# A change to a kernel

A Trainium2 kernel in raw Bass. Each change is traced through the code before it is run; then its result is given, and at the end why.

## The inputs

From the reference program:

~~~python
kernel_name = 'mk_macaron_d1_jaxref_r8_d968ab'
_drawn_inputs = setup_inputs
def setup_inputs(seed: int=0):
    np.random.seed(seed)
    _w = jnp.asarray
    def _L0_attn_setup():
        import jax, jax.numpy as jnp
        import numpy as np
        D_MODEL = 128
        N_HEADS = 4
        N_KV_HEADS = 2
        HEAD_DIM = D_MODEL // N_HEADS
        N_REP = N_HEADS // N_KV_HEADS
        EPS_RMS = 1e-06
        EPS_NORM = 1e-12
        def _rmsnorm(x, w):
            var = jnp.mean(jnp.square(x), axis=-1, keepdims=True)
            return x * jax.lax.rsqrt(var + EPS_RMS) * w
        def _l2norm(x):
            n = jnp.sqrt(jnp.sum(jnp.square(x), axis=-1, keepdims=True))
            return x / jnp.maximum(n, EPS_NORM)
        key = jax.random.key(seed)
        ks = jax.random.split(key, 8)
        B, L = (2, 512)
        s = 0.02
        return {'x': jax.random.normal(ks[0], (B, L, D_MODEL), dtype=jnp.float32), 'norm_w': jnp.ones((D_MODEL,), dtype=jnp.float32), 'Wq': jax.random.normal(ks[1], (D_MODEL, N_HEADS * HEAD_DIM), dtype=jnp.float32) * s, 'Wk': jax.random.normal(ks[2], (D_MODEL, N_KV_HEADS * HEAD_DIM), dtype=jnp.float32) * s, 'Wv': jax.random.normal(ks[3], (D_MODEL, N_KV_HEADS * HEAD_DIM), dtype=jnp.float32) * s, 'Wo': jax.random.normal(ks[4], (N_HEADS * HEAD_DIM, D_MODEL), dtype=jnp.float32) * s, 'gate': jnp.asarray(0.1, dtype=jnp.float32), 'log_temperature': jnp.asarray(np.log(10.0), dtype=jnp.float32)}
    _L0_attn_in = _L0_attn_setup()
    def _L0_ffn_setup():
        import jax, jax.numpy as jnp
        import numpy as np
        DIM = 128
        HIDDEN = 384
        SCALE = 1.0 / 127.0
        def _dequant(w_int, dtype):
            return w_int.astype(dtype) * jnp.asarray(SCALE, dtype)
        key = jax.random.key(seed)
        k_x, k_g, k_u, k_d = jax.random.split(key, 4)
        x = jax.random.normal(k_x, (4, 256, DIM), dtype=jnp.float32)
        w_gate = jax.random.randint(k_g, (HIDDEN, DIM), -127, 128, dtype=jnp.int32)
        w_up = jax.random.randint(k_u, (HIDDEN, DIM), -127, 128, dtype=jnp.int32)
        w_down = jax.random.randint(k_d, (DIM, HIDDEN), -127, 128, dtype=jnp.int32)
        return {'x': x, 'w_gate': w_gate, 'w_up': w_up, 'w_down': w_down}
    _L0_ffn_in = _L0_ffn_setup()
    _d = {'L0_attn_x': _L0_attn_in['x'], 'L0_attn_norm_w': _L0_attn_in['norm_w'], 'L0_attn_Wq': _L0_attn_in['Wq'], 'L0_attn_Wk': _L0_attn_in['Wk'], 'L0_attn_Wv': _L0_attn_in['Wv'], 'L0_attn_Wo': _L0_attn_in['Wo'], 'L0_attn_gate': _L0_attn_in['gate'], 'L0_attn_log_temperature': _L0_attn_in['log_temperature'], 'L0_ffn_w_gate': _L0_ffn_in['w_gate'], 'L0_ffn_w_up': _L0_ffn_in['w_up'], 'L0_ffn_w_down': _L0_ffn_in['w_down']}
    _x0 = _d['L0_attn_x']
    _d['L0_attn_x'] = jax.random.normal(jax.random.fold_in(jax.random.key(seed), 1), (8, 1024, 128), dtype=_x0.dtype)
    del _x0
    return _d
def setup_inputs(seed=0):
    import zlib
    import numpy as np
    out = dict(_drawn_inputs(seed))
    spreads = {'L0_attn_norm_w': (1.0, 0.6)}
    factors = {'L0_attn_Wq': 64.0, 'L0_attn_Wk': 64.0, 'L0_attn_Wv': 64.0, 'L0_attn_Wo': 64.0}
    for name, (base, spread) in spreads.items():
        noise = np.random.default_rng([zlib.crc32(name.encode()), seed]).standard_normal(out[name].shape)
        drawn = base * np.exp(spread * noise) if base else spread * noise
        out[name] = jnp.asarray(drawn.astype(out[name].dtype))
    for name, factor in factors.items():
        out[name] = (out[name] * factor).astype(out[name].dtype)
    return out
~~~

## The kernel

This version passes the check below. Parts that the changes do not touch are left out, as marked.

~~~python
import concourse.bass as bass
from concourse import mybir
from contextlib import ExitStack
dt = mybir.dt
ALU = mybir.AluOpType
ACT = mybir.ActivationFunctionType
AXX = mybir.AxisListType.X
def macaron_kernel(nc, x, norm_w, wq, wk, wv, wo, gate, log_temp, w_gate, w_up, w_down, out):
    f32, f16, bf16, i32 = dt.float32, dt.float16, dt.bfloat16, dt.int32
    P = 128
    B, L, D = x.shape
    HID = w_gate.shape[0]
    NJ = HID // P
    DQ, DK = wq.shape[1], wk.shape[1]
    HD = 32
    NH, NKV = DQ // HD, DK // HD
    NQK = NH + NKV
    TPC = 4
    CH = TPC * P
    NT = B * L // P
    NC = NT // TPC
    TPB = L // P
    QCS = L // CH
    LN_EPS, RMS_EPS, L2_MIN = 1e-5, 1e-6, 1e-12
    QSCALE = 64.0
    HOT = 32.0
# ... lines 27 to 30 left out
    with ctx:
        def sb(name, shape, d=f32):
            return ctx.enter_context(nc.sbuf_tensor(name, shape, d))
        def sem(name):
            return ctx.enter_context(nc.semaphore(name))
        X = sb("X", [P, NT, D])
        ident16 = sb("ident16", [P, P], f16)
        ident32 = sb("ident32", [P, P])
        causal = sb("causal", [P, P], bf16)
# ... lines 40 to 42 left out
        one = sb("one", [P, TPC])
# ... lines 44 to 51 left out
        NQKV = DQ + 2 * DK
# ... lines 53 to 60 left out
        hotflag = sb("hotflag", [1, 1], i32)
# ... lines 62 to 65 left out
        k_exp = sb("k_exp", [P, 1])
# ... lines 67 to 69 left out
        bns = sb("bns", [P, TPC, 6])
# ... lines 71 to 78 left out
        SG = sb("SG", [P, NJ, CH])
# ... lines 80 to 85 stand in the diff
        AXT = [sb(f"AXT{i}", [P, 2, CH], f16) for i in range(2)]
# ... lines 87 to 91 left out
        SS2 = sb("SS", [P, 2, TPC, NQK])
        R2 = sb("R", [P, 2, TPC, NQK])
        RT = sb("RT", [P, 2, TPC, NQK])
        SS = [SS2[:, i, :, :] for i in range(2)]
        R = [R2[:, i, :, :] for i in range(2)]
        QN = [sb(f"QN{i}", [P, TPC, NQK, HD]) for i in range(2)]
        ST = [sb(f"ST{i}", [P, NQK, TPC, 4, HD], f16) for i in range(2)]
        QKT = [sb(f"QKT{i}", [P, QCS, NQK, CH], f16) for i in range(2)]
# ... lines 100 to 109 left out
        ps = ctx.enter_context(nc.psum_tensor("ps", [P, 8, CH], f32))
        bank = [ps[:, 2 * i:2 * i + 2, :] for i in range(4)]
        G, U = ps[:, 0:NJ, :], ps[:, NJ:2 * NJ, :]
        XP = bank[3][:, 0, :]
        DN = bank[3][:, 1, :].rearrange("p (t d) -> p t d", t=TPC)
        SCORES = bank[0:2]
        PVD = bank[2][:, :, :]
# ... lines 117 to 124 stand in the diff
            "res", "out", "wd")]
        (a_stat, a_rstd, a_coef, a_xn, a_y, a_xh, a_xl, a_sq, a_ss, a_inv, a_qn, a_hi, a_h2, a_lo, a_full,
         a_free, a_cp, a_s, a_exp, a_pv, a_pvc, a_rd, a_on, a_oh, a_ol, a_mx, a_last) = [sem("a_" + n) for n in (
            "stat", "rstd", "coef", "xn", "y", "xh", "xl", "sq", "ss", "inv", "qn", "hi", "h2", "lo",
            "full", "free", "cp", "s", "exp", "pv", "pvc", "rd", "on", "oh", "ol", "mx", "last")]
        d_x, d_t, d_u = [[sem(f"{n}{i}") for i in range(2)] for n in ("d_x", "d_t", "d_u")]
        block = ctx.enter_context(nc.Block())
        def drive(eng, step, n, head, tail):
            for i in range(head):
                step(i, i)
            with eng.Fori(0, (n - head - tail) // 2) as it:
                for u in range(2):
# ... lines 137 to 159 stand in the diff
        def tile(c, t):
            if isinstance(c, int):
                return X[:, c * TPC + t, :]
            return X[:, bass.ds(c * TPC + t, 1), :].rearrange("p t d -> p (t d)")
        def o_norm(e, m, first=False):
# ... lines 165 to 172 left out
            e.activation(OH[:, :], ON[:, :], ACT.Copy).then_inc(a_oh, 1)
# ... lines 174 to 180 stand in the diff
                g = c + NC * ph
# ... lines 182 to 220 left out
            early = [[(op, 0) for op in stages], [(op, 1) for op in stages]]
            if ph:
                early = [[(op, c) for c in range(4) for op in stages], [(x_lo, 0)]]
# ... lines 224 to 226 left out
                return
# ... lines 228 to 235 stand in the diff
                if k >= 2 or ph:
                    e.wait_ge(s_xn, g - 1)
                e.tensor_tensor(RS[k % 2][:, :], MV[k % 2][:, :, 1], eps_ln[:, :], ALU.add)\
                    .then_inc(s_rstd, 1)
                e.tensor_tensor(NM[k % 2][:, :], MV[k % 2][:, :, 0], minus[:, :], ALU.mult)\
                    .then_inc(s_rstd, 1)
                e.wait_ge(s_rstd, 4 * g + 2)
                e.tensor_tensor(RS[k % 2][:, :], RS[k % 2][:, :], nhalf[:, 0:TPC], ALU.pow)\
                    .then_inc(s_rstd, 1)
                e.wait_ge(s_rstd, 4 * g + 3)
                e.tensor_tensor(NB[k % 2][:, :], NM[k % 2][:, :], RS[k % 2][:, :], ALU.mult)\
                    .then_inc(s_rstd, 1)
            def h_lo(k, c):
                e.wait_ge(s_hh, c + NC * ph + 1)
                e.tensor_tensor(HL[k % 2][:, :, :], H[k % 2][:, NW:, :], HH[k % 2][:, :, :],
                                ALU.subtract).then_inc(s_hl, 1)
            early = [[(rstd, 0), (rstd, 1)]]
            if ph:
                early += [[(rstd, 2), (rstd, 3)]]
            if when is not None:
# ... lines 256 to 263 stand in the diff
                if k >= 2 or ph:
                    e.wait_ge(s_xp, g - 1)
                for t in range(TPC):
                    i = e.activation(XN[k % 2][:, t, :], tile(c, t), ACT.Identity,
                                     bias=NB[k % 2][:, t:t + 1], scale=RS[k % 2][:, t:t + 1])
                i.then_inc(s_xn, 1)
            def x_hi(k, c):
                g = c + NC * ph
                e.wait_ge(s_xp, g + 1)
                if k >= 2 or ph:
                    e.wait_ge(s_up, g - 1)
                e.activation(XT[k % 2][:, 0, :], XP, ACT.Copy).then_inc(s_xh, 1)
            def silu(k, c):
# ... lines 277 to 281 left out
            def h_hi(k, c):
                e.wait_ge(s_h, c + NC * ph + 1)
                e.activation(HH[k % 2][:, :, :], H[k % 2][:, NW:, :], ACT.Copy).then_inc(s_hh, 1)
# ... lines 285 to 290 stand in the diff
            if when is not None:
# ... lines 292 to 300 stand in the diff
                if k >= 1 or ph:
# ... lines 302 to 312 left out
            def gate_(k, c):
# ... lines 314 to 349 left out
            def last_wo(k, c):
# ... lines 351 to 353 left out
            early = [(x_t, 0)]
            if ph:
                early += [(x_t, 1)]
            if when is not None:
# ... lines 358 to 364 stand in the diff
                    i_ = e.matmul(dst[:, t * P:(t + 1) * P], o_[:, t * P:(t + 1) * P],
                                  QKVO[:, wp, NQKV:], start=a == 0, stop=a == 2)
            return i_
        groups = [(qc, i) for qc in range(QCS) for i in range(TPC * (qc + 1))]
        NG = len(groups)
        G0 = TPC
# ... lines 371 to 376 stand in the diff
            return [("m", half, h, t, kb) for h in range(NH) for t in range(TPC)
                    for kb in range(half + 1)]
        def bank_uses(shift):
# ... lines 380 to 382 left out
            def uses_in(k, g):
# ... lines 384 to 386 left out
            seq = [(None, u) for u in planned(FIRST) + planned(LATE)] + \
                  [(k, u) for k in range(B) for g in range(NG) for u in uses_in(k, g)]
            reads = {a_cp: 0, a_free: 0}
            USE = {}
            for n, (k, u) in enumerate(seq):
                s = a_cp if u[0] == "qkv" else a_free
                reads[s] += 1
                USE[k, u] = (n, s, reads[s])
# ... lines 395 to 415 stand in the diff
                G = b * NG + g
# ... lines 417 to 421 left out
                for h in range(2):
                    o = SCORES[hp][:, h, 0:n]
                    i_ = e.matmul(o, QKT[k % 2][:, i // TPC, NH + hp, i % TPC * P:(i % TPC + 1) * P],
                                  QKT[k % 2][:, qc, 2 * hp + h, CH - n:CH], start=True, stop=True)
                if diag:
                    for h in range(2):
                        i_ = e.matmul(SCORES[hp][:, h, 0:P], ident16[:, :], causal[:, :], start=False,
                                      stop=True, skip_group_check=True)
                i_.then_inc(a_s, 1)
            def weigh(k, b, g):
# ... lines 432 to 438 left out
                done = i >= TPC * qc
# ... lines 440 to 445 left out
                for h in range(NH):
                    i_ = e.matmul(PVD[HD * h:HD * h + HD, 1, CH - n:CH], ones32[:, :],
                                  PT[g % 2][:, h, 0:n], start=i == 0, stop=done,
                                  skip_group_check=True)
                i_.then_inc(a_pv, 1)
# ... lines 451 to 458 stand in the diff
                    else:
                        await_read(e, pk, b + (pk - k), pu)
                if u[0] == "qkv":
                    half = u[1]
                    e.wait_ge(d_x[half], rb * 16 + 16)
# ... lines 464 to 470 stand in the diff
                    half, h, t, kb = u[1:]
                    if (h, t, kb) == (0, 0, 0):
# ... lines 473 to 495 stand in the diff
                        scores(k, b, g + 1, 0)
                        scores(k, b, g + 1, 1)
                    elif k + 1 < B:
                        scores(k + 1, b + 1, 0, 0)
                        scores(k + 1, b + 1, 0, 1)
                    weigh(k, b, g)
                    if k == 0 and g == 0:
                        for u in late:
                            use(None, None, u)
                    if k == B - 1 and g == 6:
                        await_read(e, B - 2, B - 2, ("wo", 0))
                        ffn_pe(e, 1, 0, 0)
                    for u in uses_in(k, g):
                        use(k, b, u)
            drive(e, step, B, 1, 3)
            for i in (1, 0):
# ... lines 512 to 518 stand in the diff
                for hp in range(2):
# ... lines 520 to 524 left out
            def x_hi(m, half):
                e.wait_ge(a_xn, m + 1)
                if m is not half:
                    e.wait_ge(d_x[half], (m - half) * 8)
                e.activation(AS[half][:, 0, :, :], AN[half][:, :, :], ACT.Copy).then_inc(a_xh, 1)
            def qkv_out(kk, m, k, b, half):
                for c in range(2):
                    src = await_full(e, k, b, ("qkv", half, c))
                    t0 = half * TPC + 2 * c
                    e.activation(V[kk % 2][:, t0:t0 + 2, :], src.rearrange("p (t n) -> p t n", t=2),
                                 ACT.Copy).then_inc(a_cp, 1)
                await_read(e, k, b, ("qkv", half, 1))
                t0 = half * TPC
                if not (isinstance(m, int) and m < 1):
                    e.wait_ge(a_ss, 2 * m - 1)
                e.activation(SQ[:, :, :], V[kk % 2][:, t0:t0 + TPC, 0:DQ + DK], ACT.Square)\
                    .then_inc(a_sq, 1)
            def stack_hi(m, half):
                e.wait_ge(a_qn, m + 1)
                if not (isinstance(m, int) and m < 2):
                    e.wait_ge((d_u if shift else d_t)[half], (m - half) * 8)
                e.activation(ST[half][:, :, :, 0, :].rearrange("p h t d -> p t h d"),
                             QN[half][:, :, :, :], ACT.Copy).then_inc(a_hi, 1)
            def pv_out(m, G, first=False):
                e.wait_ge(a_pv, G)
                if not first:
                    e.wait_ge(a_on, m)
# ... lines 552 to 563 stand in the diff
                m0 = 2 * (b + 1)
                for g in range(NG):
# ... lines 566 to 588 left out
                    if k + 2 < B and g in (9, 10):
                        x_hi(m0 + 2 + (g == 10), int(g == 10))
            drive(e, step, B, 1, 3)
# ... lines 592 to 597 stand in the diff
                e.tensor_tensor(rv[half][:, :], AMV[half][:, :, 1], eps_ln[:, :], ALU.add).then_inc(a_coef, 1)
                e.wait_ge(a_coef, 5 * m + 1)
                e.tensor_tensor(RMS[half][:, :], rv[half][:, :], eps_rms[:, :], ALU.mult).then_inc(a_coef, 1)
# ... lines 601 to 606 stand in the diff
                e.tensor_tensor(B1[half][:, :], rv[half][:, :], AMV[half][:, :, 0], ALU.mult).then_inc(a_coef, 1)
            def x_lo(m, half):
# ... lines 609 to 611 left out
            def stack_lo(m, half):
# ... lines 613 to 615 left out
                                ST[half][:, 0:NH, :, 0, :], ALU.subtract)
# ... lines 617 to 623 stand in the diff
            rstds(2, 0)
# ... lines 625 to 627 left out
            def step(k, b):
                m0 = 2 * (b + 1)
                nxt = k + 1 < B
                later = k + 2 < B
                if later:
                    rstds(m0 + 2, 0)
                if k >= 1:
                    o_lo(e, b * 2 - 1)
                if not nxt:
                    ffn_pool(e, 1, 0)
                    ffn_pool(e, 1, 1)
                if later:
                    rstds(m0 + 3, 1)
                if nxt:
                    stack_lo(m0, 0)
                    stack_lo(m0 + 1, 1)
                o_lo(e, b * 2)
                if later:
                    x_lo(m0 + 2, 0)
                    x_lo(m0 + 3, 1)
# ... lines 648 to 675 stand in the diff
                for t in range(TPC):
# ... lines 677 to 679 left out
            def sums(m, half):
                e.wait_ge(a_sq, m + 1)
                e.tensor_reduce(SS[half][:, :, :], SQ[:, :, :].rearrange("p t (h d) -> p t h d", d=HD),
                                AXX, ALU.add).then_inc(a_ss, 1)
# ... lines 684 to 706 stand in the diff
                e.tensor_tensor(
                    QN[half][:, :, :, :],
                    V[kk % 2][:, t0:t0 + TPC, 0:DQ + DK].rearrange("p t (h d) -> p t h d", d=HD),
                    R[half][:, :, :].unsqueeze(3).to_broadcast([P, TPC, NQK, HD]), ALU.mult)\
# ... lines 711 to 717 stand in the diff
            def rows(m, k, b, half):
# ... lines 719 to 733 left out
            def wo_out(k, b, u, c):
# ... lines 735 to 750 stand in the diff
                rows(half, None, None, half)
# ... lines 752 to 755 left out
            def step(k, b):
                m0 = (b + 1) * 2
# ... lines 758 to 765 left out
                if later:
                    stats(m0 + 3, m0 + 3, 1)
# ... lines 768 to 779 stand in the diff
                    stack_hi2(m0, 0)
# ... lines 781 to 791 left out
                if later:
                    add_norm(m0 + 2, m0 + 2, 0)
                    add_norm(m0 + 3, m0 + 3, 1)
# ... lines 795 to 814 stand in the diff
                            transpose=True).then_inc(done, 16)
            def qk(m):
# ... lines 817 to 820 left out
                stack(m, NQK, d_t[m % 2])
# ... lines 822 to 835 stand in the diff
            e.dma_start(X[:, 0:TPC, :], xt[:, 0:TPC, :]).then_inc(s_xin[0], 16)
            e.dma_start(w_int[:, 0:NJ, :], w_gate.rearrange("(j p) d -> p j d", p=P)).then_inc(s_w, 16)
            e.dma_start(w_int[:, NJ:2 * NJ, :], w_up.rearrange("(j p) d -> p j d", p=P))\
                .then_inc(s_w, 16)
            e.dma_start(w_int[:, 2 * NJ:3 * NJ, :], w_down.rearrange("d (j p) -> d j p", p=P))\
                .then_inc(s_w, 16)
            e.dma_start(X[:, TPC:2 * TPC, :], xt[:, TPC:2 * TPC, :]).then_inc(s_xin[1], 16)
            for c in range(2, NC):
# ... lines 844 to 851 stand in the diff
                    .then_inc(s_out, 16)
            e.wait_ge(s_out, NC * 16)
        @block.gpsimd
        def _(e):
# ... lines 856 to 872 left out
            e.affine_select(out=causal[:, :], in_=causal[:, :], compare_op=ALU.is_ge, fill=MASKED,
                            base=0, pattern=[[1, P]], channel_multiplier=-1).then_inc(s_const, 1)
            ffn_pool(e, 0, 0)
# ... lines 876 to 884 stand in the diff
        def _(e):
            e.dma_start(qkvo[:, 0:DQ], wq).then_inc(s_wo_in, 16)
            e.dma_start(qkvo[:, DQ:DQ + DK], wk).then_inc(s_wo_in, 16)
# ... lines 888 to 890 left out
            e.dma_start(gate_t[:, :], bass.AP(gate.tensor, 0, on_all)).then_inc(s_wo_in, 16)
            e.dma_start(lt_t[:, :], bass.AP(log_temp.tensor, 0, on_all)).then_inc(s_wo_in, 16)
# ... lines 893 to 898 stand in the diff
                lo, hi = 8 * r, min(8 * r + 8, 6 * NJ)
# ... lines 900 to 908 stand in the diff
            n = [0]
            def link(i):
                n[0] += 1
                i.then_inc(s_one, 1)
                e.wait_ge(s_one, n[0])
# ... lines 914 to 920 left out
            e.wait_ge(s_wo_in, 7 * 16)
            link(e.tensor_scalar(qkvo[:, 0:NQKV], qkvo[:, 0:NQKV], normw[:, 0:1], None, ALU.mult))
# ... lines 923 to 928 stand in the diff
            link(e.tensor_scalar(m4[:, 2:3].bitcast(i32), m4[:, 1:2].bitcast(i32), 0x7f800000, None,
# ... lines 930 to 951 left out
            e.wait_ge(s_wpe, 6)
# ... lines 953 to 958 stand in the diff
                link(e.tensor_tensor(QKVO[:, 1, :], qkvo[:, :], QKVO[:, 0, :], ALU.subtract))
                link(e.tensor_scalar(k_lim[:, :], ipw[:, 2:3], ipw[:, 2:3], None, ALU.mult))
# ... lines 961 to 977 stand in the diff
            e.wait_ge(s_const, 2)
            e.wait_ge(s_wprep, 1)
            e.matmul(bank[0][0:4, 0, 0:P], colmax[:, :], ident32[:, :], is_transpose=True,
                     start=True, stop=True).then_inc(s_wpe, 1)
# ... lines 982 to 987 stand in the diff
                dst = w_bank[r].bitcast(f16)
# ... lines 989 to 992 left out
            e.matmul(bank[1][0:1, 1, 0:P], lomax[:, :], ident32[:, :], is_transpose=True,
                     start=True, stop=True).then_inc(s_wpe, 1)
            ffn_pe(e, 0, 0, 0)
# ... lines 996 to 1010 stand in the diff
def kernel(**inputs):
# ... lines 1012 to 1016 left out
    for name in _INS:
# ... lines 1018 to 1021 left out
        args.append(nc.dram_tensor(f"in_{name}", a.shape, mybir.dt.from_np(a.dtype),
                                   kind="ExternalInput").ap())
    shape = arrays["in_L0_attn_x"].shape
    args.append(nc.dram_tensor("result", shape, mybir.dt.float32, kind="ExternalOutput").ap())
# ... lines 1026 to 1028 left out
~~~

## The check

Each version is built for the chip and then run in the instruction-level simulator with its race detector on. The run must end, and the outputs must be finite and agree with the reference within bounds. A version can fail by a data race, a semaphore race, a deadlock, NaN or inf, wrong values, a read of memory that it has not written, or a refusal by the build. The simulator fills memory that was never written with NaN and refuses most reads of bytes that still belong to an earlier tile.

## Change 1, to the kernel above

~~~diff
--- before.py
+++ after.py
@@ -80,6 +80,7 @@
         H = [sb(f"H{i}", [P, NJ, CH]) for i in range(2)]
         HH = [sb(f"HH{i}", [P, NJ - NW, CH], f16) for i in range(2)]
         HL = [sb(f"HL{i}", [P, NJ - NW, CH], f16) for i in range(2)]
+        abns = sb("abns", [P, TPC, 6])
         AMV = [sb(f"AMV{i}", [P, TPC, 2]) for i in range(2)]
         AN = [sb(f"AN{i}", [P, TPC, P]) for i in range(2)]
         AS = [sb(f"AS{i}", [P, 2, TPC, P], f16) for i in range(2)]
@@ -117,8 +118,8 @@
         MB = [bank[3][:, i, :] for i in range(2)]
         w_bank = [bank[2][:, 0, :], bank[2][:, 1, :], bank[0][:, 1, :]]
         s_xin = [sem(f"s_xin{i}") for i in range(2)]
-        (s_w, s_wo_in, s_one, s_wready, s_wprep, s_wt, s_wpe, s_kact, s_const) = [sem("s_" + n) for n in (
-            "w", "wo_in", "one", "wready", "wprep", "wt", "wpe", "kact", "const")]
+        (s_w, s_wo_in, s_one, s_wready, s_wprep, s_wt, s_wpe, s_kact, s_const, s_hot) = [sem("s_" + n) for n in (
+            "w", "wo_in", "one", "wready", "wprep", "wt", "wpe", "kact", "const", "hot")]
         (s_stat, s_rstd, s_xn, s_xp, s_xh, s_xl, s_gate, s_up, s_silu, s_h, s_hh, s_hl, s_dn,
          s_res, s_out, s_wd) = [sem("s_" + n) for n in (
             "stat", "rstd", "xn", "xp", "xh", "xl", "gate", "up", "silu", "h", "hh", "hl", "dn",
@@ -137,23 +138,26 @@
                     step(head + u, it * 2 + (head + u))
             for i in range(n - tail, n):
                 step(i, i)
-        def pipeline(eng, ops, early=(), after={}):
+        def pipeline(eng, ops, early=(), after={}, end=0):
             lo, hi = min(o for o, _ in ops), max(o for o, _ in ops)
             first = 2 - lo
-            first += (NC - hi - first) % 2
+            last = NC - hi - end
+            first += (last - first) % 2
             def step(k, c):
                 for off, op in ops:
                     if 0 <= k + off < NC and (op, k + off) not in early:
                         op(k + off, c + off)
-            for i in range(-hi, first):
-                step(i, i)
-            with eng.Fori(0, (NC - hi - first) // 2) as it:
-                for u in range(2):
-                    step(first + u, it * 2 + (first + u))
-            for i in range(NC - hi, NC - lo):
+            def single(i):
                 step(i, i)
                 if i in after:
                     after[i]()
+            for i in range(-hi, first):
+                single(i)
+            with eng.Fori(0, (last - first) // 2) as it:
+                for u in range(2):
+                    step(first + u, it * 2 + (first + u))
+            for i in range(last, NC - lo):
+                single(i)
         def tiles(c):
             return X[:, bass.ds(c * TPC, TPC), :] if not isinstance(c, int) else \
                 X[:, c * TPC:(c + 1) * TPC, :]
@@ -174,7 +178,7 @@
         def o_lo(e, m):
             e.wait_ge(a_oh, m + 1)
             e.tensor_tensor(OL[:, :], ON[:, :], OH[:, :], ALU.subtract).then_inc(a_ol, 1)
-        def ffn_dve(e, ph, when=None, after={}):
+        def ffn_dve(e, ph, when=None, after={}, end=0):
             def stats(k, c):
                 if ph == 0:
                     e.wait_ge(s_xin[k % 2], (c - k % 2) * 8 + 16)
@@ -228,8 +232,8 @@
             early = sum(early, [])
             pipeline(e, [(0, hidden), (2, x_lo), (1, last_o_norm), (5, stats), (5, sums_there),
                          (0, last_wo_out), (-1, residual), (5, aggregate)],
-                     early, after)
-        def ffn_pool(e, ph, when=None, after={}):
+                     early, after, end)
+        def ffn_pool(e, ph, when=None, after={}, end=0):
             def rstd(k, c):
                 g = c + NC * ph
                 e.wait_ge(s_stat, 2 * g + 2)
@@ -256,8 +260,8 @@
                 for op, c in early[when]:
                     op(c, c)
                 return
-            pipeline(e, [(4, rstd), (0, h_lo)], sum(early, []), after)
-        def ffn_act(e, ph, when=None, after={}):
+            pipeline(e, [(4, rstd), (0, h_lo)], sum(early, []), after, end)
+        def ffn_act(e, ph, when=None, after={}, end=0, project_out=None):
             def normalise(k, c):
                 g = c + NC * ph
                 e.wait_ge(s_rstd, 4 * g + 4)
@@ -285,6 +289,9 @@
             def last_o_hi(k, c):
                 if ph and k == 0:
                     o_hi(e, 2 * B - 1)
+            def first_out(k, c):
+                if ph == 0 and k == NC - 1:
+                    project_out()
             early = [(normalise, 0)]
             if ph:
                 early += [(normalise, 1), (x_hi, 0), (normalise, 2)]
@@ -292,9 +299,10 @@
                 op, c = early[when]
                 op(c, c)
                 return
-            pipeline(e, [(0, silu), (2, x_hi), (0, last_o_hi), (3, normalise), (0, h_hi)],
-                     early, after)
-        def ffn_pe(e, ph, low, when=None):
+            pipeline(e, [(0, silu), (2, x_hi), (0, last_o_hi), (3, normalise), (0, first_out),
+                         (0, h_hi)],
+                     early, after, end)
+        def ffn_pe(e, ph, low, when=None, after={}):
             def x_t(k, c):
                 g = c + NC * ph
                 e.wait_ge(s_xn, g + 1)
@@ -358,7 +366,8 @@
                 op, c = early[when]
                 op(c, c)
                 return
-            pipeline(e, [(1, gate_), (-1, down), (1, up), (0, last_wo), (3, x_t)], early)
+            pipeline(e, [(1, gate_), (-1, down), (1, up), (0, last_wo), (3, x_t)], early,
+                     after)
         def project(e, dst):
             for t in range(TPC):
                 for a, (o_, wp) in enumerate([(OH, 0), (OL, 0), (OH, 1)]):
@@ -371,6 +380,7 @@
         USES = {0: [("qkv", 0, 0), ("qkv", 0, 1)], 1: [("qkv", 1, 0), ("qkv", 1, 1)],
                 3: [("wo", 1)], 8: [("rows", 0)], 10: [("wo", 0)], 11: [("rows", 1)]}
         MOVED = {0: [], 1: [], 3: USES[0], 4: USES[1]}
+        FIRST_BANKS = [XP] + [ps[:, i, :] for i in range(3)]
         FIRST = [("qkv", h, c) for h in range(2) for c in range(2)] + [("rows", 0)]
         LATE = [("rows", 1)]
         def row_uses(half):
@@ -395,21 +405,23 @@
             in_batch = [u for g in range(NG) for u in uses_in(1, g)]
             PER = {a_cp: sum(u[0] == "qkv" for u in in_batch),
                    a_free: sum(u[0] != "qkv" for u in in_batch), a_full: len(in_batch)}
+            def home(n):
+                return FIRST_BANKS[n] if n < 4 else MB[n % 2]
             def at_batch(s, k, b, v):
                 return v if k is None or isinstance(b, int) else v + (b - k) * PER[s]
             def await_full(e, k, b, u):
                 n = USE[k, u][0]
                 e.wait_ge(a_full, at_batch(a_full, k, b, n + 1))
-                return MB[n % 2]
+                return home(n)
             def await_read(e, k, b, u):
                 n, s, v = USE[k, u]
                 e.wait_ge(s, at_batch(s, k, b, v))
-            return uses_in, await_full, await_read, seq, USE
+            return uses_in, await_full, await_read, seq, USE, home
         def width(g):
             qc, i = groups[g]
             return CH - max(0, i - TPC * qc) * P
-        def att_pe(e, shift):
-            uses_in, _, await_read, seq, USE = bank_uses(shift)
+        def att_pe(e, shift, first_half=None):
+            uses_in, _, await_read, seq, USE, home = bank_uses(shift)
             def scores(k, b, g, hp):
                 qc, i = groups[g]
                 n = width(g)
@@ -451,8 +463,8 @@
             def use(k, b, u):
                 rb = 0 if k is None else b + 1 if u[0] != "wo" else b - u[1]
                 n = USE[k, u][0]
-                q = n % 2
-                if n >= 2:
+                dst = home(n)
+                if n >= 4:
                     pk, pu = seq[n - 2]
                     if k is None or isinstance(b, int):
                         await_read(e, pk, pk, pu)
@@ -464,7 +476,7 @@
                     for t in range(2):
                         tt = 2 * u[2] + t
                         for a, (xp, wp) in enumerate([(0, 0), (1, 0), (0, 1)]):
-                            i_ = e.matmul(MB[q][:, t * NQKV:(t + 1) * NQKV],
+                            i_ = e.matmul(dst[:, t * NQKV:(t + 1) * NQKV],
                                           AXT[half][:, xp, tt * P:(tt + 1) * P],
                                           QKVO[:, wp, 0:NQKV], start=a == 0, stop=a == 2)
                 elif u[0] == "m":
@@ -473,23 +485,33 @@
                         e.wait_ge(d_t[half], rb * 16 + 16)
                     kp = 0 if k is None else (k + 1) % 2
                     n_ = CH if kb < half else (t + 1) * P
-                    i_ = e.matmul(MB[q][:, 0:n_], QKT[kp][:, half, h, t * P:(t + 1) * P],
+                    i_ = e.matmul(dst[:, 0:n_], QKT[kp][:, half, h, t * P:(t + 1) * P],
                                   QKT[kp][:, kb, NH + h // 2, 0:n_], start=True, stop=True)
                     if kb == half:
-                        i_ = e.matmul(MB[q][:, t * P:(t + 1) * P], causal[:, :], ident16[:, :],
+                        i_ = e.matmul(dst[:, t * P:(t + 1) * P], causal[:, :], ident16[:, :],
                                       start=False, stop=True, skip_group_check=True)
                 else:
                     e.wait_ge(a_ol, rb * 2 + u[1] + 1)
                     if (k, u) == (B - 1, ("wo", 0)):
                         e.wait_ge(s_xl, NC + 1)
-                    i_ = project(e, MB[q])
+                    i_ = project(e, dst)
                 i_.then_inc(a_full, 1)
-            first = [u for k, u in seq if k is None and u[:2] != ("m", 1)]
-            late = [u for k, u in seq if k is None and u not in first]
-            for u in first:
-                use(None, None, u)
+            if first_half is not None:
+                e.wait_ge(s_silu, NC)
+                for c in range(2):
+                    use(None, None, ("qkv", first_half, c))
+                return
+            first = [u for k, u in seq if k is None and u[0] != "qkv" and u[:2] != ("m", 1)]
+            late = [u for k, u in seq if k is None and u[0] != "qkv" and u not in first]
+            e.wait_ge(a_cp, 4)
+            e.wait_ge(s_h, NC)
+            if shift:
+                e.wait_ge(s_res, NC)
+                for u in first:
+                    use(None, None, u)
             scores(0, 0, 0, 0)
             scores(0, 0, 0, 1)
+            e.wait_ge(s_res, NC)
             def step(k, b):
                 for g in range(NG):
                     if g + 1 < NG:
@@ -512,7 +534,7 @@
                 await_read(e, B - 1, B - 1, ("wo", i))
             ffn_pe(e, 1, 0, 1)
         def att_act(e, shift, first=None):
-            _, await_full, await_read, _, _ = bank_uses(shift)
+            _, await_full, await_read, _, _, _ = bank_uses(shift)
             def exps(k, b, g):
                 n = width(g)
                 G = b * NG + g
@@ -552,12 +574,14 @@
                 for i in range(2):
                     e.activation(PVS[:, i, :], PVD[:, i, :], ACT.Copy).then_inc(a_pvc, 1)
             if first is not None:
-                x_hi(first[1], first[1])
+                what, half = first
+                if what == "x_hi":
+                    x_hi(half, half)
+                elif what == "qkv_out":
+                    qkv_out(0, half, None, None, half)
+                else:
+                    stack_hi(half, half)
                 return
-            for half in range(2):
-                qkv_out(0, half, None, None, half)
-            stack_hi(0, 0)
-            stack_hi(1, 1)
             exps(0, 0, 0)
             HEAD = {5: 0, 6: 1, 7: 2, 9: 3}
             def step(k, b):
@@ -592,6 +616,9 @@
             pv_out(B * 2 - 1, B * NG)
         def att_pool(e, first=None):
             def rstds(m, half):
+                rstds_a(m, half)
+                rstds_b(m, half)
+            def rstds_a(m, half):
                 e.wait_ge(a_stat, 2 * m + 2)
                 if not (isinstance(m, int) and m < 2):
                     e.wait_ge(a_y, m - 1)
@@ -601,6 +628,7 @@
                 e.wait_ge(a_coef, 5 * m + 2)
                 e.tensor_tensor(RMS[half][:, :], RMS[half][:, :], AMV[half][:, :, 1], ALU.add)
                 e.tensor_tensor(rv[half][:, :], rv[half][:, :], nhalf[:, 0:TPC], ALU.pow).then_inc(a_coef, 1)
+            def rstds_b(m, half):
                 e.wait_ge(a_coef, 5 * m + 3)
                 e.tensor_tensor(RMS[half][:, :], RMS[half][:, :], nhalf[:, 0:TPC], ALU.pow).then_inc(a_rstd, 1)
                 e.tensor_tensor(A1[half][:, :], rv[half][:, :], one[:, :], ALU.add).then_inc(a_coef, 1)
@@ -617,7 +645,7 @@
                 e.tensor_tensor(ST[half][:, NH:NQK, :, 1, :], qn[:, NH:NQK, :, :],
                                 ST[half][:, NH:NQK, :, 0, :], ALU.subtract).then_inc(a_lo, 1)
             if first is not None:
-                {"rstds": rstds, "x_lo": x_lo}[first[0]](first[1], first[1])
+                {"rstds_a": rstds_a, "rstds_b": rstds_b, "x_lo": x_lo}[first[0]](first[1], first[1])
                 return
             stack_lo(0, 0)
             stack_lo(1, 1)
@@ -648,28 +676,29 @@
             drive(e, step, B, 1, 3)
             o_lo(e, B * 2 - 1)
         def att_dve(e, shift, first=None):
-            _, await_full, await_read, _, _ = bank_uses(shift)
+            _, await_full, await_read, _, _, _ = bank_uses(shift)
             def stats(m, c, half):
                 if not (isinstance(m, int) and m < 2):
                     e.wait_ge(a_coef, 5 * m - 5)
                 if not (isinstance(m, int) and m < 1):
                     e.wait_ge(a_stat, 2 * m)
                 for t in range(TPC):
-                    i = e.bn_stats(bns[:, t, :], tile(c, t))
+                    i = e.bn_stats(abns[:, t, :], tile(c, t))
                 i.then_inc(a_stat, 1)
                 e.wait_ge(a_stat, 2 * m + 1)
                 e.memset(bridge[:, :], 0.0)
                 for t in range(TPC):
-                    i = e.bn_aggr(AMV[half][:, t, :], bns[:, t, :])
+                    i = e.bn_aggr(AMV[half][:, t, :], abns[:, t, :])
                 i.then_inc(a_stat, 1)
-            def normalise(m, c, half):
+            def normalise(m, c, half, part=(0, TPC)):
                 e.wait_ge(a_rstd, m + 1)
                 if not (isinstance(m, int) and m < 2):
                     e.wait_ge(a_xl, m - 1)
-                for t in range(TPC):
+                for t in range(*part):
                     i = e.tensor_scalar(AN[half][:, t, :], tile(c, t), AMV[half][:, t, 0:1],
                                         RMS[half][:, t:t + 1], ALU.subtract, ALU.mult)
-                i.then_inc(a_xn, 1)
+                if part[1] == TPC:
+                    i.then_inc(a_xn, 1)
             def add_norm(m, c, half):
                 e.wait_ge(a_coef, 5 * m + 5)
                 e.wait_ge(a_xn, m + 1)
@@ -684,23 +713,20 @@
                 e.wait_ge(a_ss, 2 * m + 1)
                 e.tensor_scalar(SS[half][:, :, :], SS[half][:, :, :], 1.0 / (QSCALE * QSCALE), k_lim[:, 0:1],
                                 ALU.mult, ALU.max).then_inc(a_ss, 1)
-            def norms(b):
-                n = 10 * b
-                e.wait_ge(a_ss, 4 * b + 4)
-                e.tensor_scalar(R2[:, :, :, :].bitcast(i32), SS2[:, :, :, :].bitcast(i32), -0.5,
-                                float(0x5f3759df), ALU.mult, ALU.add).then_inc(a_inv, 1)
+            def norms(n, ss, lo, hi):
+                e.wait_ge(a_ss, ss)
+                S2, Y, T = SS2[:, lo:hi, :, :], R2[:, lo:hi, :, :], RT[:, lo:hi, :, :]
+                e.tensor_scalar(Y.bitcast(i32), S2.bitcast(i32), -0.5, float(0x5f3759df), ALU.mult,
+                                ALU.add).then_inc(a_inv, 1)
                 for r in range(3):
                     e.wait_ge(a_inv, n + 3 * r + 1)
-                    e.scalar_tensor_tensor(RT[:, :, :, :], R2[:, :, :, :], -0.5, SS2[:, :, :, :],
-                                           ALU.mult, ALU.mult).then_inc(a_inv, 1)
+                    e.scalar_tensor_tensor(T, Y, -0.5, S2, ALU.mult, ALU.mult).then_inc(a_inv, 1)
                     e.wait_ge(a_inv, n + 3 * r + 2)
-                    e.tensor_tensor(RT[:, :, :, :], RT[:, :, :, :], R2[:, :, :, :], ALU.mult)\
-                        .then_inc(a_inv, 1)
+                    e.tensor_tensor(T, T, Y, ALU.mult).then_inc(a_inv, 1)
                     e.wait_ge(a_inv, n + 3 * r + 3)
-                    e.scalar_tensor_tensor(R2[:, :, :, :], RT[:, :, :, :], 1.5, R2[:, :, :, :],
-                                           ALU.add, ALU.mult).then_inc(a_inv, 1)
-            def unit(kk, b, m, half):
-                e.wait_ge(a_inv, 10 * b + 10)
+                    e.scalar_tensor_tensor(Y, T, 1.5, Y, ALU.add, ALU.mult).then_inc(a_inv, 1)
+            def unit(kk, done, m, half):
+                e.wait_ge(a_inv, done)
                 if not (isinstance(m, int) and m < 2):
                     e.wait_ge(a_lo, m - 1)
                 t0 = half * TPC
@@ -711,7 +737,7 @@
                     .then_inc(a_qn, 1)
             def stack_hi2(m, half):
                 e.wait_ge(a_hi, m + 1)
-                if shift:
+                if shift and not (isinstance(m, int) and m < 2):
                     e.memset(ST[half][:, 0:NH, :, 3, 0:2], 0.0)
                 e.tensor_copy(ST[half][:, 0:NH, :, 1, :], ST[half][:, 0:NH, :, 0, :])
                 e.tensor_copy(ST[half][:, NH:NQK, :, 2, :], ST[half][:, NH:NQK, :, 0, :]).then_inc(a_h2, 1)
@@ -735,16 +761,20 @@
                 src = await_full(e, k, b, u).rearrange("p (t d) -> p t d", t=TPC)
                 e.scalar_tensor_tensor(tiles(c), src, k_wo[:, 0:1], tiles(c), ALU.mult, ALU.add)\
                     .then_inc(a_free, 1)
+            if first == "units":
+                sums(0, 0)
+                norms(0, 2, 0, 1)
+                unit(0, 10, 0, 0)
+                sums(1, 1)
+                stack_hi2(0, 0)
+                norms(10, 4, 1, 2)
+                unit(0, 20, 1, 1)
+                stack_hi2(1, 1)
+                return
             if first is not None:
-                {"stats": stats, "normalise": normalise, "add_norm": add_norm}[first[0]](
-                    first[1], first[1], first[1])
+                what, half, *part = first
+                {"stats": stats, "normalise": normalise, "add_norm": add_norm}[what](half, half, half, *part)
                 return
-            sums(0, 0)
-            sums(1, 1)
-            norms(0)
-            for half in range(2):
-                unit(0, 0, half, half)
-                stack_hi2(half, half)
             stats(2, 2, 0)
             stats(3, 3, 1)
             for half in range(2):
@@ -768,12 +798,12 @@
                 if nxt:
                     sums(m0, 0)
                     sums(m0 + 1, 1)
-                    norms(b + 1)
+                    norms(10 * b + 20, 4 * b + 8, 0, 2)
                 if k >= 1:
                     wo_out(k, b, ("wo", 1), b * 2 - 1)
                 if nxt:
-                    unit(k + 1, b + 1, m0, 0)
-                    unit(k + 1, b + 1, m0 + 1, 1)
+                    unit(k + 1, 10 * b + 30, m0, 0)
+                    unit(k + 1, 10 * b + 30, m0 + 1, 1)
                 if k == 0:
                     o_norm(e, b * 2, True)
                 if nxt:
@@ -795,20 +825,22 @@
                 if nxt:
                     rows(m0 + 1, k, b, 1)
             drive(e, step, B, 1, 3)
-        def by_heat(e, att):
-            hot = e.value_load(hotflag[0:1, 0:1], min_val=0, max_val=1)
+        def is_hot(e):
+            e.wait_ge(s_hot, 1)
+            return e.value_load(hotflag[0:1, 0:1], min_val=0, max_val=1)
+        def by_heat(e, att, hot):
             with e.If(hot > 0):
                 att(e, True)
             with e.Else():
                 att(e, False)
+        def turn_x(e, m):
+            e.wait_ge(a_xl, m + 1)
+            if m >= 2:
+                e.wait_ge(a_cp, 2 * m - 2)
+            e.dma_start(AXT[m % 2].rearrange("p s (t n) -> p (s t) n", n=P),
+                        AS[m % 2].rearrange("p s t n -> p (s t) n"), transpose=True)\
+                .then_inc(d_x[m % 2], 16)
         def turn(e, shift):
-            def x(m):
-                e.wait_ge(a_xl, m + 1)
-                if m >= 2:
-                    e.wait_ge(a_cp, 2 * m - 2)
-                e.dma_start(AXT[m % 2].rearrange("p s (t n) -> p (s t) n", n=P),
-                            AS[m % 2].rearrange("p s t n -> p (s t) n"), transpose=True)\
-                    .then_inc(d_x[m % 2], 16)
             def stack(m, heads, done):
                 e.dma_start(QKT[m // QCS % 2][:, m % 2, 0:heads, :].rearrange("p h (t n) -> p (h t) n", n=P),
                             ST[m % 2][:, 0:heads, :, :, :].rearrange("p h t s d -> p (h t) (s d)"),
@@ -822,14 +854,12 @@
                 if shift:
                     e.wait_ge(a_mx, 3 * m + 3)
                     stack(m, NH, d_u[m % 2])
-            x(0)
-            x(1)
             for k in range(B):
                 for half in range(2):
                     qk(2 * k + half)
                 for half in range(2):
                     if k + 1 < B:
-                        x(2 * k + 2 + half)
+                        turn_x(e, 2 * k + 2 + half)
         on_all = [[0, P], [1, 1]]
         @block.sync
         def _(e):
@@ -844,8 +874,10 @@
                 e.wait_ge(s_xin[c % 2], (c // 2) * 16)
                 e.dma_start(X[:, c * TPC:(c + 1) * TPC, :], xt[:, c * TPC:(c + 1) * TPC, :])\
                     .then_inc(s_xin[c % 2], 16)
-            e.wait_ge(s_wready, 2)
-            by_heat(e, turn)
+            hot = is_hot(e)
+            for half in range(2):
+                turn_x(e, half)
+            by_heat(e, turn, hot)
             for c in range(NC):
                 e.wait_ge(s_res, NC + c + 1)
                 e.dma_start(ot[:, c * TPC:(c + 1) * TPC, :], X[:, c * TPC:(c + 1) * TPC, :])\
@@ -876,9 +908,12 @@
             e.wait_ge(s_wt, 3)
             e.tensor_tensor(WD[:, :, :], WT[:, 0, 2 * NJ:2 * NJ + NW, :], WT[:, 1, 2 * NJ:2 * NJ + NW, :],
                             ALU.add).then_inc(s_wd, 1)
-            ffn_pool(e, 0, None, {NC - 3: lambda: att_pool(e, ("rstds", 0)),
-                               NC - 2: lambda: att_pool(e, ("rstds", 1)),
-                               NC - 1: lambda: [att_pool(e, ("x_lo", h)) for h in range(2)]})
+            ffn_pool(e, 0, None, {NC - 8: lambda: att_pool(e, ("rstds_a", 0)),
+                                  NC - 7: lambda: att_pool(e, ("rstds_b", 0)),
+                                  NC - 6: lambda: att_pool(e, ("rstds_a", 1)),
+                                  NC - 5: lambda: att_pool(e, ("rstds_b", 1)),
+                                  NC - 3: lambda: att_pool(e, ("x_lo", 0)),
+                                  NC - 2: lambda: att_pool(e, ("x_lo", 1))}, 4)
             att_pool(e)
             ffn_pool(e, 1)
         @block.scalar
@@ -893,6 +928,7 @@
             e.wait_ge(s_wo_in, 7 * 16)
             e.activation(k_exp[:, :], lt_t[:, :], ACT.Exp).then_inc(s_kact, 1)
             ffn_act(e, 0, 0)
+            hot = is_hot(e)
             w16 = WT[:, :, :, :].rearrange("p s j n -> p (s j) n")
             for r in range(3):
                 e.wait_ge(s_wpe, 3 + r)
@@ -900,9 +936,14 @@
                 src = w_bank[r].bitcast(f16).rearrange("p (j n) -> p j n", n=P)
                 e.activation(w16[:, lo:hi, :], src[:, 0:hi - lo, :], ACT.Copy).then_inc(s_wt, 1)
             e.wait_ge(s_wready, 1)
-            ffn_act(e, 0, None, {NC - 1: lambda: [att_act(e, False, ("x_hi", h)) for h in range(2)]})
+            ffn_act(e, 0, None, {NC - 4: lambda: att_act(e, False, ("x_hi", 0)),
+                                 NC - 2: lambda: att_act(e, False, ("x_hi", 1)),
+                                 NC - 1: lambda: att_act(e, False, ("qkv_out", 1))},
+                    1, lambda: att_act(e, False, ("qkv_out", 0)))
+            for half in range(2):
+                att_act(e, False, ("stack_hi", half))
             e.wait_ge(s_wready, 2)
-            by_heat(e, att_act)
+            by_heat(e, att_act, hot)
             ffn_act(e, 1)
         @block.vector
         def _(e):
@@ -923,6 +964,8 @@
             e.tensor_reduce(colmax[:, 2:3], qkvo[:, 0:NQKV], AXX, ALU.max, apply_absolute_value=True)
             e.tensor_reduce(colmax[:, 3:4], qkvo[:, NQKV:], AXX, ALU.max, apply_absolute_value=True)\
                 .then_inc(s_wprep, 1)
+            e.wait_ge(s_kact, 1)
+            e.tensor_scalar(hotflag[:, :], k_exp[0:1, 0:1], HOT, None, ALU.is_gt).then_inc(s_hot, 1)
             e.wait_ge(s_wpe, 1)
             link(e.tensor_reduce(m4[:, 0:1], bank[0][0:4, 0, 0:P], AXX, ALU.max))
             link(e.tensor_scalar(m4[:, 1:2], m4[:, 0:1], 1e-30, None, ALU.max))
@@ -953,6 +996,7 @@
             link(e.tensor_reduce(lo1[:, :], bank[1][0:1, 1, 0:P], AXX, ALU.max))
             e.tensor_scalar(loflag[:, :], lo1[:, :], 0.0, None, ALU.is_gt).then_inc(s_wready, 1)
             def attention_weights():
+                e.wait_ge(s_hot, 1)
                 link(e.tensor_scalar(qkvo[:, 0:NQKV], qkvo[:, 0:NQKV], ipw[:, 2:3], None, ALU.mult))
                 link(e.tensor_scalar(qkvo[:, NQKV:], qkvo[:, NQKV:], ipw[:, 3:4], None, ALU.mult))
                 link(e.tensor_copy(QKVO[:, 0, :], qkvo[:, :]))
@@ -961,17 +1005,25 @@
                 link(e.tensor_scalar(k_lim[:, :], k_lim[:, :], (L2_MIN / QSCALE) ** 2, 1e-37, ALU.mult,
                                      ALU.max))
                 link(e.tensor_scalar(k_wo[:, :], gate_t[:, :], pw[:, 2:3], pw[:, 3:4], ALU.mult, ALU.mult))
-                e.wait_ge(s_kact, 1)
-                link(e.tensor_scalar(hotflag[:, :], k_exp[0:1, 0:1], HOT, None, ALU.is_gt))
                 e.tensor_scalar(k_exp[:, :], k_exp[:, :], 1.0 / (QSCALE * QSCALE), None, ALU.mult)\
                     .then_inc(s_wready, 1)
-            def first_rows(stage):
-                for half in range(2):
-                    att_dve(e, False, (stage, half))
-            ffn_dve(e, 0, None, {NC - 4: lambda: first_rows("stats"),
-                              NC - 1: lambda: (first_rows("normalise"), attention_weights()),
-                              NC: lambda: first_rows("add_norm")})
-            by_heat(e, att_dve)
+            def first_rows(*stage):
+                return lambda: att_dve(e, False, stage)
+            flags = []
+            def weights_and_flag():
+                attention_weights()
+                flags.append(is_hot(e))
+            ffn_dve(e, 0, None, {-1: weights_and_flag,
+                                 NC - 9: first_rows("stats", 0),
+                                 NC - 8: first_rows("stats", 1),
+                                 NC - 6: first_rows("normalise", 0, (0, 2)),
+                                 NC - 5: first_rows("normalise", 0, (2, TPC)),
+                                 NC - 4: first_rows("normalise", 1, (0, 2)),
+                                 NC - 3: first_rows("normalise", 1, (2, TPC)),
+                                 NC - 1: lambda: att_dve(e, False, "units")}, 4)
+            for half in range(2):
+                first_rows("add_norm", half)()
+            by_heat(e, att_dve, flags[0])
             ffn_dve(e, 1)
         @block.tensor
         def _(e):
@@ -982,6 +1034,7 @@
             e.wait_ge(s_wprep, 2)
             e.matmul(bank[1][:, 0, 0:4], m4[:, 3:4].to_broadcast([4, P]), ident32[0:4, 0:4],
                      start=True, stop=True).then_inc(s_wpe, 1)
+            hot = is_hot(e)
             e.wait_ge(s_wprep, 3)
             blocks = [(s, j) for s in range(2) for j in range(3 * NJ)]
             for r in range(3):
@@ -996,15 +1049,16 @@
             e.wait_ge(s_wt, 3)
             e.wait_ge(s_wready, 1)
             low = e.value_load(loflag[0:1, 0:1], min_val=0, max_val=1)
-            def ffn(ph):
+            def ffn(ph, after={}):
                 with e.If(low > 0):
-                    ffn_pe(e, ph, 1)
+                    ffn_pe(e, ph, 1, None, after)
                 with e.Else():
-                    ffn_pe(e, ph, 0)
-            ffn(0)
-            e.wait_ge(s_res, NC)
-            e.wait_ge(s_wready, 2)
-            by_heat(e, att_pe)
+                    ffn_pe(e, ph, 0, None, after)
+            def first_projection(half):
+                e.wait_ge(s_wready, 2)
+                att_pe(e, False, half)
+            ffn(0, {NC - 2: lambda: first_projection(0), NC - 1: lambda: first_projection(1)})
+            by_heat(e, att_pe, hot)
             ffn(1)
 _INS = ["L0_attn_x", "L0_attn_norm_w", "L0_attn_Wq", "L0_attn_Wk", "L0_attn_Wv", "L0_attn_Wo",
         "L0_attn_gate", "L0_attn_log_temperature", "L0_ffn_w_gate", "L0_ffn_w_up", "L0_ffn_w_down"]
~~~

### Trace

1. Hunks in order.
- `abns` [P,4,6] is added (96 bytes per partition), and semaphore `s_hot`.
- `pipeline` gains `end`, peels more trips, and runs `after` in the prologue too.
- `ffn_dve/pool/act/pe` pass `end` and `after`; `ffn_act` gains `first_out`.
- `FIRST_BANKS` and `home(n)` put uses 0..3 in PSUM banks 6, 0, 1, 2.
- `att_pe` gets `first_half` and new waits `a_cp`, `s_h`, `s_res`.
- `att_act`, `att_pool` and `att_dve` split their first rows into hooks; `norms` takes counts and a half range; `normalise` takes a `part`.
- `stack_hi2` skips its memset for m < 2.
- `is_hot` and `turn_x` move out of `by_heat` and `turn`; `hotflag` is written earlier.
- The engine bodies register hooks at step numbers.

2. Constants: B=8, L=1024, NC=16, TPC=4, QCS=2, NJ=3. Does each hook key fall on a peeled step?
- DVE: lo=-1, hi=5, end=4, so first=3, last=7. The loop covers 3..6; singles are -5..2 and 7..16. Keys -1, 7, 8, 10, 11, 12, 13, 15 are all singles.
- Pool: first=2, last=8; singles end 8..15. Keys 8, 9, 10, 11, 13, 14 fit.
- ACT: first=2, last=12; singles 12..15. Keys 12, 14, 15 fit, and `k == NC - 1` is met with a plain integer at step 15.
- PE: first=3, last=13; singles 13..16. Keys 14 and 15 fit.
Every loop length is even, so k%2 matches c%2. With end=0 the phase 1 bounds are as before.

3. `hotflag`. DVE does `e.wait_ge(s_kact, 1)`, then writes it with `.then_inc(s_hot, 1)`. ACT raises `s_kact` right after `s_wo_in`, before anything from DVE is needed. Each reader goes through `e.wait_ge(s_hot, 1)`. Could the later in-place scale of `k_exp` overtake the flag's read? `attention_weights` opens with `e.wait_ge(s_hot, 1)`, so it cannot. The DVE register is loaded at step -1, outside any loop.

4. Statistics chain for the first two row blocks. DVE after 7 runs stats(0), `a_stat`=2; after 8 stats(1), which waits `a_stat`>=2 before rewriting `abns`, then `a_stat`=4. X chunks 0 and 1 get their residual at steps 1 and 2, long before. The FFN keeps `bns`, so interleaved FFN statistics do not clobber `abns`.
Pool after 8: rstds_a(0) takes `a_coef` to 3; after 9, rstds_b(0) waits 5m+3=3 and goes to 5, `a_rstd`=1; after 10 and 11 m=1 runs 6..10, `a_rstd`=2. The order a0, b0, a1, b1 keeps the fixed counts valid.
DVE normalise(0) after 10 and 11 waits `a_rstd`>=1. Only part (2,4) increments `a_xn`; VectorE is FIFO, so part (0,2) precedes it. Part m=1 follows after 12 and 13.

5. Conversion chain. ACT x_hi(0) after 12 needs `a_xn`>=1 from DVE 11. Pool x_lo(0) after 13 needs `a_xh`>=1. SP `turn_x(0)` needs `a_xl`>=1 and raises `d_x[0]` to 16. x_hi(1) after ACT 14 needs DVE 13; x_lo(1) after Pool 14 needs ACT 14. No edge points to a later step so far.

6. Can the tail form a cycle? PE step 14 runs gate(15), down(13), up(15), then the hook: `s_wready`>=2 (DVE step -1), `s_silu`>=16, `d_x[0]`>=16. silu(15) is ACT step 15's first operation and needs gate(15), already issued. ACT then runs `first_out`, needing uses 0 and 1, which PE's hook supplies. ACT h_hi(15) follows and needs hidden(15), DVE step 15's first operation. DVE step 15 also needs down(14), issued at PE step 15 after hook 14. HL(14) comes from Pool 14, which needs only ACT 14. PE hook 15 needs `d_x[1]`, from Pool after 14. PE step 16 runs down(15) after Pool 15, which needs ACT's h_hi(15). No cycle closes.

7. DVE "units" after 15: sums(0) waits `a_sq`=1 from `first_out`. norms(0,2,0,1) takes `a_inv` to 10; unit(0) waits 10. sums(1) waits `a_sq`=2: ACT's qkv_out(1) after 15 needs `a_ss`>=1, already raised by sums(0), and uses 2 and 3. stack_hi2(0) waits `a_hi`>=1: ACT stack_hi(0) runs after qkv_out(1) and needs `a_qn`=1, given by unit(0). norms(10,4,1,2) ends at 20, unit waits 20. Residual(15) follows at step 16 and waits for nothing that waits on it.
Batch step b=0: norms starts at n=20, `a_ss`>=8; unit waits 30. b=1: n=30, unit 40. Two halves at 10 each replace one 10, so the shift by ten is consistent.

8. PSUM ownership. Use 0 writes bank 6 (XP). Its last FFN readers are x_hi(15) on ACT step 13 and x_lo(15) on DVE step 13. `s_silu`>=16 follows both: silu(15) comes after ACT 13, and the single SG buffer needs hidden(14) read, a later FIFO DVE instruction. The wait inside silu is left out, as are the gate's waits on `s_xl`.
Uses 1, 2, 3 write banks 0, 1, 2, the G banks, read by silu(15). Does hidden also read G? That line is left out; a buffer named SG filled by `silu` and the separate `s_h` wait agree with hidden reading only SG and U. U is banks 3..5, untouched by the projections. down uses bank 7. ACT reads bank 6 while PE fills bank 0, so no bank collision of the sort the Trainium skill's PSUM page describes arises.
Within a bank, the second column group starts after the first has finished, so clearing the written bits costs nothing.

9. After the FFN, scores use banks 0..3. `a_cp`>=4 covers the readers of 0, 1, 2; `s_h`>=16 covers bank 3. PVD (banks 4, 5) is also behind `s_h`. Use 4 goes to MB[0]=bank 6: it waits for seq[2], and `a_cp`>=4 already covers use 0. Use 5 goes to bank 7, DN: under shift `first` waits `s_res`>=16; otherwise the wait before `step` covers it. Consumers take `home(n)` through `await_full`, so address and count agree. PE issues 0, 1, 2, 3 in seq order, matching `a_full`.

10. Does the hot path lose the zeroing of slot 3? The first blocks now run with shift False, which never zeroed it; the cold path contracts all four slots, so slot 3 must be initialised elsewhere, in lines left out. Blocks m >= 2, after `rows` has written the slot, still memset it.

11. add_norm now comes after units and step 16; it modifies X after both normalise parts, in DVE order. Pool rstds(2) waits `a_y`>=1; Pool first runs stack_lo, fed by units, so no cycle. SP transposes stay on one queue. New operands are slices of buffers the same engines already used; `abns` is written before `bn_aggr`. Whether V or SQ alias an FFN buffer is in lines left out; nothing printed says so.

12. Weighing: no fault was reached. The riskiest new access is the projection into banks 6 and 0..2 while FFN chunk 15 is still finishing; `e.wait_ge(s_silu, NC)` closes it, with `a_cp` and `s_h` guarding the scores. The remaining doubt is the omitted bodies of silu and hidden. The forecast is a pass.

Verdict before the run: it passes the check (chance of passing: 80 in 100).

### Result

The version passed the check. It also gave the right result on a Trainium2 chip.

## Why change 1 passed

A near version read memory that it had not written, or went out of bounds:

~~~text
RuntimeError: Attempt to read data for sbuf tensor AS0 (id: 65) accessed memory that's uninitialized
~~~

From that version to this one:

~~~diff
--- before.py
+++ after.py
@@ -262,5 +262,5 @@
                 return
             pipeline(e, [(4, rstd), (0, h_lo)], sum(early, []), after, end)
-        def ffn_act(e, ph, when=None, after={}, project_out=None):
+        def ffn_act(e, ph, when=None, after={}, end=0, project_out=None):
             def normalise(k, c):
                 g = c + NC * ph
@@ -302,5 +302,5 @@
             pipeline(e, [(0, silu), (2, x_hi), (0, last_o_hi), (3, normalise), (0, first_out),
                          (0, h_hi)],
-                     early, after)
+                     early, after, end)
         def ffn_pe(e, ph, low, when=None, after={}):
             def x_t(k, c):
@@ -940,5 +940,5 @@
                                  NC - 2: lambda: att_act(e, False, ("x_hi", 1)),
                                  NC - 1: lambda: att_act(e, False, ("qkv_out", 1))},
-                    lambda: att_act(e, False, ("qkv_out", 0)))
+                    1, lambda: att_act(e, False, ("qkv_out", 0)))
             for half in range(2):
                 att_act(e, False, ("stack_hi", half))
~~~

The new hooks run only at peeled steps: `after` is looked up inside `single(i)`, never inside the `Fori`. A key that falls in the loop is dropped silently at build time. This rule comes from the code.

ACT is the case in which the two versions differ. Its offsets run 0 to 3 and NC is 16. With `end=1`, `last = NC - hi - end` is 12, `first` stays 2, the loop covers 2 to 11, and 12 to 15 are single. The key `NC - 4`, which is 12, therefore emits `x_hi(0, 0)`, the write of `AS[0][:, 0, :, :]`.

The near version called `pipeline` without `end`. There `last` is 13, `first` becomes 3, and the loop covers 3 to 12. Key 12 is swallowed, while 14 and 15 still run. So `x_hi(0, 0)` is never issued, and nothing fills the high part of `AS0` before the first block needs it. The message names `AS0` as uninitialized, which fits exactly.

It does not name the reader. It is likely Pool's `x_lo(0)`: `x_hi(1)` still raises `a_xh` to 1, which would satisfy a wait for one increment, though the wait in `x_lo` is not printed. `turn_x(e, 0)` also reads `AS[0]`.

The trace in hindsight. The forecast was right. Step 2 decided it: it compared every hook key with the singles of its pipeline, including ACT's `first=2, last=12; singles 12..15`, which recounts correctly. Step 12 ranked the early projection into banks 6, 0, 1 and 2 as riskiest; the near run failed at a hook key instead, which step 2 had closed.

One clause of step 1 is false: `ffn_pe` gains and passes `after` but no `end`. Step 2 still counted PE rightly, with `end` at 0 (`last` is 13).

Steps 8, 10 and 11 rested on left-out lines: the bodies of `silu` and `hidden`, the initial zeroing of slot 3, and possible aliasing of V or SQ. The pass and the chip run show no fault from them on these inputs, but do not show the unprinted lines.

To carry over. When work is hung on step numbers of a software pipeline that is partly rolled into a loop, compute the loop bounds for each engine and confirm every key lands on a peeled step; in this code a key inside the loop emits nothing and raises no error.
